# A change to a kernel

A Trainium2 kernel in raw Bass. Each change is traced through the code before it is run; then its result is given, and at the end why.

## The inputs

From the reference program:

~~~python
kernel_name = 'mk_decoder_postln_d1_seqx_r4_4fc5f6'
~~~

The reference program's inputs, by name, type and shape:

~~~text
x: float32 [2, 512, 1024]
ctx_4096: float32 [2, 1024, 1024]
L0_attn_wq: float32 [4096, 1024]
L0_attn_wk: float32 [1024, 1024]
L0_attn_wv: float32 [1024, 1024]
L0_attn_wo: float32 [1024, 4096]
L0_xattn_x1_scale: float32 [1]
L0_xattn_x1_zp: float32 [1]
L0_xattn_x2_scale: float32 [1]
L0_xattn_x2_zp: float32 [1]
L0_ffn_w_gate: float32 [2752, 1024]
L0_ffn_w_up: float32 [2752, 1024]
L0_ffn_w_down: float32 [1024, 2752]
~~~

## The kernel

This version passes the check below. Parts that the changes do not touch are left out, as marked.

~~~python
from contextlib import ExitStack
import concourse.bass as bass
from concourse import mybir
F32 = mybir.dt.float32
F32R = mybir.dt.float32r
BF16 = mybir.dt.bfloat16
U32 = mybir.dt.uint32
U8 = mybir.dt.uint8
I32 = mybir.dt.int32
ALU = mybir.AluOpType
ACT = mybir.ActivationFunctionType
AX_X = mybir.AxisListType.X
P = 128
BATCH, SEQ, DM = 2, 512, 1024
TOK = BATCH * SEQ
TILES = TOK // P
TPB = SEQ // P
DC = DM // P
HQ, HKV, HD = 32, 8, 128
GROUP = HQ // HKV
UNITS = GROUP * BATCH
# ... lines 22 to 41 left out
QUADS = (HQ + 2 * HKV) // 2
KH = DC // 2
# ... lines 44 to 52 left out
FIRST_SLOT = 5
G1, G2, G3, G4, G5, G6, G7 = range(7)
G_FIRST, G_LAST = 2, FC - 2
def wait(engine, semaphore, count):
    if not isinstance(count, int) or count > 0:
        engine.wait_ge(semaphore, count)
def build(nc, x_rows, x_cols, w_att, ctx_rows, x1_scale, x1_zp, x2_scale, x2_zp, w_gu, w_down, out):
    with ExitStack() as stack:
        def sem(name):
            return stack.enter_context(nc.semaphore(name))
# ... lines 63 to 73 left out
        ident_bf = place("ident_bf", [P, P], BF16)
# ... lines 75 to 150 left out
        x_q = place("x_q", [P, 2, DM], BF16, at_t + 8192)
        x2_whole = place("x2_whole", [P, DC, P], F32, at_t + 20480)
        ctx_sum = place("ctx_sum", [P, BATCH, DM], F32, at_r4 + 32768)
        x_qt = place("x_qt", [P, 2, DC, P], BF16, at_r4 + 40960)
        at_x = xo_at[PA11]
        xt_h = place("xt_h", [P, DC, TOK], F32R, at_x)
        xt_l = place("xt_l", [P, DC, TOK], F32R, at_x + 32768)
# ... lines 158 to 168 left out
        xb_h = place("xb_h", [P, DC, SEQ], F32R, fast(48))
        xb_l = place("xb_l", [P, DC, SEQ], F32R, fast(64))
# ... lines 171 to 175 left out
        xb_raw = place("xb_raw", [P, DC, SEQ], F32, fast(144 - 8))
# ... lines 177 to 205 left out
        def bank(i):
            return ps[:, i, :]
# ... lines 208 to 255 left out
        exp_done = sem("exp_done")
        inverted = sem("inverted")
        p_normed = sem("p_normed")
        pt_done = sem("pt_done")
        p_high = sem("p_high")
        p_low = sem("p_low")
        p_masked = sem("p_masked")
        pv_done = sem("pv_done")
        o_high = sem("o_high")
        o_low = sem("o_low")
        wo_done = sem("wo_done")
        y_added = sem("y_added")
        ctx_loaded = [sem("ctx_loaded0"), sem("ctx_loaded1")]
        ctx_scaled = sem("ctx_scaled")
        ctx_rounded = sem("ctx_rounded")
        ctx_quant = sem("ctx_quant")
        sum_done = sem("sum_done")
        sum_ready = sem("sum_ready")
        ln_step = [sem(f"ln_step{k}") for k in range(3)]
        ln_var = [sem(f"ln_var{k}") for k in range(3)]
        ln_root = [sem(f"ln_root{k}") for k in range(3)]
        ln_scale = [sem(f"ln_scale{k}") for k in range(3)]
        ln_done = [sem(f"ln_done{k}") for k in range(3)]
        x_scaled_done = sem("x_scaled_done")
# ... lines 280 to 286 stand in the diff
        x1_moved = sem("x1_moved")
        cross_done = sem("cross_done")
        cross_added = sem("cross_added")
        x2_turned = sem("x2_turned")
        x2_copied = sem("x2_copied")
        x2_low = sem("x2_low")
        sizes_ready = sem("sizes_ready")
        sample_loaded = sem("sample_loaded")
        size_step = sem("size_step")
        fr_loaded = [sem("fr_loaded0"), sem("fr_loaded1")]
        fu_made = sem("fu_made")
        fu_checked = sem("fu_checked")
        fu_added = sem("fu_added")
        fu_kept = [sem("fu_kept0"), sem("fu_kept1")]
        misfit_found = sem("misfit_found")
        misfit_row = sem("misfit_row")
        misfit_sum = sem("misfit_sum")
        path_chosen = sem("path_chosen")
        stored = sem("stored")
        one_path = [sem(f"one_path{k}") for k in range(38)]
        of_fast = iter(one_path)
        x2_kept = next(of_fast)
        x2_back = [next(of_fast), next(of_fast)]
# ... lines 310 to 363 left out
        k_rows = nc.dram_tensor("k_rows", (HKV, BATCH, P, SEQ), F32).ap()
        v_rows = nc.dram_tensor("v_rows", (HKV, BATCH, P, SEQ), F32).ap()
        q_rows = nc.dram_tensor("q_rows", (HKV, GROUP, BATCH, P, SEQ), F32).ap()
        wo_high = nc.dram_tensor("wo_high", (HKV + 1, GROUP, P, DM), F32).ap()
        wo_low = nc.dram_tensor("wo_low", (HKV + 1, GROUP, P, DM), F32).ap()
# ... lines 369 to 372 left out
        def contexts(g, j, first, last):
            if not first and not last and j in (1, 3):
                return [(g * 2 + (j // 2 - 2), j // 2, g)]
            if last and 1 <= j <= 4:
                k = 2 * (HKV - 2) + j - 1
# ... lines 378 to 449 left out
        OUT_BLOCKS = HKV * 2 * TILES
# ... lines 451 to 453 left out
        u_dn = nc.dram_tensor("u_dn", (FC + 3, P, DM), BF16).ap()
        x2_rows = nc.dram_tensor("x2_rows", (TILES, P, DM), F32).ap()
        def is_down(s):
            return s >= EARLY_GU if s < EARLY else (s - EARLY) % UNITS >= 6
        def size_of(s):
            return 2 if is_down(s) else s % 2
        def tile_of(g, s, gu, dn, gu_lead=0, lead=0):
            if s < EARLY:
                return dn[FC - EARLY_D + s - EARLY_GU + lead] if is_down(s) else gu[FC - 1 + gu_lead, s]
            j = s - EARLY
            if is_down(s):
                return dn[g * 2 + (j - 8 + lead)]
            return gu[g * 3 + (j // 2 - 3 + gu_lead), j % 2]
        def place_of(s):
            return s % 2 + (2 if s >= EARLY else 0)
        def unit_at(s):
            return f_down[place_of(s)] if is_down(s) else f_unit[place_of(s)]
        def early_tile(n, k):
            if n < UNITS_FROM or n >= UNITS_FROM + len(EARLY_STEPS) or k not in EARLY_STEPS[n - UNITS_FROM]:
                return None
            before = EARLY_STEPS[:n - UNITS_FROM]
            return sum(len(steps) for steps in before) + EARLY_STEPS[n - UNITS_FROM].index(k)
# ... lines 476 to 481 stand in the diff
        U_STEPS = 2
        def g_count(n):
            return n - (G_FIRST - 1)
        def g_at(n, k):
            if isinstance(n, int) and n == G_LAST:
                return n * 7 - 15 + (G1, G6, G2, G7, G4, G5, None, G3).index(k) + 1
            if isinstance(n, int) and n == G_LAST - 1 and k == G3:
                return g_at(G_LAST, G5) + 1
            if isinstance(n, int) and n == G_FIRST and k != G3:
                return (G1, G6, G2, G7, G5, G4).index(k) + 1
            return n * 7 + ((G1, G6, None, G2, G7, G5, G4).index(k) - 14 if k != G3 else -5)
        def s_count(n, k):
            return n * 4 + (k + 1 - 4 * G_FIRST)
        S3_SLOT, S2_SLOT, S1_SLOT, S4_SLOT = range(4)
        def sum_place(parity, k):
            return {S3_SLOT: parity, S2_SLOT: 2, S1_SLOT: 3, S4_SLOT: 4 + parity}[k]
        def g_bank(n, k):
            first = 4 if n % 2 == 0 else 0
            return bank(first + {G1: 0, G2: 0, G6: 1, G7: 1, G5: 2, G3: 2, G4: 3}[k])
        def g_weight(parity, k):
            if k in (G1, G2, G4):
                half = 0 if k == G1 else 1
# ... lines 504 to 536 left out
        def _(sp):
            def quad_source(n, row):
                if n < HKV:
                    return w_att[2 * n % HKV + row, n // (HKV // 2)]
                head = 2 * (n - HKV) + row
                return w_att[head // GROUP, 2 + head % GROUP]
            def quad_rows(n, row, b):
                if n < HKV:
                    return (k_rows, v_rows)[n // (HKV // 2)][2 * n % HKV + row, b]
                head = 2 * (n - HKV) + row
# ... lines 547 to 624 left out
            def slot(g, j, first, last):
# ... lines 626 to 645 left out
                if not first and j in (0, 2):
                    if last:
                        for odd in range(2):
                            load_context(2 * (HKV - 2) + j + odd, odd)
# ... lines 650 to 701 left out
                        keep_head(head // GROUP, head % GROUP + e, e, head + e + 1)
                        if head + 2 < HQ:
                            load_head((head + 2) // GROUP, (head + 2) % GROUP + e, e, None)
            keep_tile(None, EARLY - 1)
            for j in range(UNITS):
                slot(0, j, True, False)
            wait_kept(QUADS)
            for j in range(UNITS):
                slot(1, j, False, False)
            with sp.Fori(2, HKV - 1) as g:
                for j in range(UNITS):
                    slot(g, j, False, False)
            for j in range(UNITS):
                slot(HKV - 1, j, False, True)
            def load_chunk(n, e):
                for i in range(2):
                    sp.dma_start(plain(gq[e][:, i, :]), u_gu[n + 10, i]).then_inc(gq_loaded[e], 16)
            def load_next(n, e):
                sp.wait_ge(g_done, g_at(n - 2, G4))
                sp.wait_ge(ws_made, s_count(n, S4_SLOT) - 8)
                load_chunk(n, e)
            def keep_x2(t):
                sp.wait_ge(ln_done[1], t + 1)
# ... lines 725 to 731 stand in the diff
            path = choose(sp)
# ... lines 733 to 738 stand in the diff
                        sp.wait_ge(x2_turned, t)
                        sp.wait_ge(x2_kept, 16 * (t + 1))
                        load_chunk(e, e)
                sp.wait_ge(x2_kept, 16 * TILES)
                sp.wait_ge(whole_done, 7)
                load_chunk(2, 0)
                sp.wait_ge(whole_done, 9)
                load_chunk(3, 1)
                sp.wait_ge(early_added, 4)
                sp.wait_ge(u_product, EARLY_UNITS)
                with sp.Fori(2, D_NEAR + 2) as r:
                    for odd in range(2):
                        load_next(r * 2 + odd, odd)
                    load_down(r - 2)
                with sp.Fori(D_NEAR + 2, G_LAST // 2) as r:
                    for odd in range(2):
                        load_next(r * 2 + odd, odd)
                load_next(G_LAST, 0)
                sp.wait_ge(g_done, g_at(G_LAST, G2))
                for c in range(D_NEAR, FC - 1):
                    sp.dma_start(d_far[:, c - D_NEAR, :], u_dn[c + 3]).then_inc(ud_late[(c - D_NEAR) // 8], 16)
                sp.dma_start(d_far[P - REST:P, FC - 1 - D_NEAR, :], u_dn[FC - 1 + 3][0:REST, :]).then_inc(ud_late[1], 16)
                sp.dma_start(d_far[0:P - REST, FC - 1 - D_NEAR, :], u_dn[FC - 1 + 3][REST:P, :]).then_inc(ud_late[1], 16)
                sp.wait_ge(g_done, g_at(G_LAST, G4))
                for t in range(TILES):
                    sp.dma_start(rows2[:, t, :], x2_rows[t]).then_inc(x2_back[t // TPB], 16)
                for t in range(TILES):
                    sp.wait_ge(ln_done[2], t + 1)
# ... lines 767 to 772 stand in the diff
                    for i in range(2):
                        sp.wait_ge(f_low, c * 2 + (i - 1))
                        sp.dma_start(w_raw[:, i, :], w_gu[c, i]).then_inc(f_loaded[i], 16)
                for part in range(2):
                    for i in range(2):
                        if part == 0:
                            sp.wait_ge(f_low, 2 * FC - 1 + i)
                        else:
                            sp.wait_ge(d_low, FC - 1 + i)
                        sp.dma_start(w_raw[:, i, :], w_down[i]).then_inc(d_loaded[i], 16)
                    with sp.Fori(1, FC // 2) as c:
                        for i in range(2):
                            sp.wait_ge(d_low, c * 2 + (part * FC + i - 1))
                            sp.dma_start(w_raw[:, i, :], w_down[c * 2 + i]).then_inc(d_loaded[i], 16)
                for t in range(TILES):
                    sp.wait_ge(rows_done, t + 1)
                    sp.dma_start(out[t], resid[:, t, :]).then_inc(stored, 16)
                sp.wait_ge(stored, 16 * TILES)
        @block.tensor
        def _(pe):
            def plain_product(k, x_block, into, w, start, stop):
                xh, xl = x_operand(x_block)
                pe.wait_ge(w_low, block_count(0, w))
# ... lines 796 to 854 left out
            def turn_probs(g, j):
# ... lines 856 to 860 left out
                wait(pe, p_low, n)
# ... lines 862 to 864 left out
            def values(g, j):
# ... lines 866 to 879 left out
                last.then_inc(pv_done, 1)
            def turn_values(g, b):
                pe.wait_ge(v_loaded, g * BATCH * 16 + (b * 16 + 16))
                wait(pe, p_low, g * UNITS + b * GROUP)
# ... lines 884 to 910 left out
            def out_tile(t):
                if t == TPB:
                    pe.wait_ge(o_low, HKV * UNITS)
# ... lines 914 to 917 left out
            def slot_of(g, j, first, last):
                early = first and j < 6
                scores(g, j)
                if early:
                    for event in SLOT_PRODUCTS[j]:
                        product(*late_product(event))
                else:
                    out_slot(g, j, 0, last)
                if not first or j >= 2:
                    values(g, j - 2)
                if not first or j >= 1:
                    turn_probs(g, j - 1)
                if not early:
                    out_slot(g, j, 1, last)
                if j % GROUP == 0:
                    turn_values(g, j // GROUP)
            def sum_context(b, half):
                pe.wait_ge(ctx_quant, (b + 1) * KC)
                pe.wait_ge(cur_copied, HKV * UNITS)
                pe.wait_ge(merged, HKV * UNITS)
                wait(pe, sum_ready, b)
                for c in range(KC):
                    last = pe.matmul(bank(2 + half), ones_bf[:, :],
# ... lines 941 to 957 stand in the diff
                    pe.wait_ge(sum_ready, 1)
                    pe.wait_ge(path_chosen, 1)
                wait(pe, shift_ready, t)
                for c in range(KC):
                    last = pe.matmul(bank(5)[:, 0:1], x_qt[:, t % 2, c, :], ones_bf[:, 0:1],
                                     start=(c == 0), stop=(c == KC - 1))
                last.then_inc(rows_summed, 1)
                wait(pe, cross_added, t)
                for half in range(NH):
                    for c in range(KC):
                        last = pe.matmul(bank(half), x_qt[:, t % 2, c, :],
                                         ctx_quantised((t // TPB) * KC + c)[:, half * HALF:(half + 1) * HALF],
                                         start=(c == 0), stop=(c == KC - 1))
                last.then_inc(cross_done, 1)
            def turn_x2(t, general):
                pe.wait_ge(ln_done[1], t + 1)
                wait(pe, x2_copied, t if general else min(t, TPB))
                if not general:
                    wait(pe, x2_taken, t - TPB)
                if t == 0:
                    pe.wait_ge(sum_ready, BATCH)
                for c in range(DC):
                    last = pe.transpose(bank(2 + c // 4)[:, (c % 4) * P:(c % 4 + 1) * P],
                                        resid[:, t, c * P:(c + 1) * P], ident[:, :])
                last.then_inc(x2_turned, 1)
            def slot(i, general=False):
                if i + 2 < TILES:
# ... lines 985 to 992 stand in the diff
            plain_product(1, X11, 7, PS1, True, False)
            plain_product(2, X12, 1, PA11, True, False)
            plain_product(3, X12, 6, PS1, True, False)
            plain_product(4, X21, 0, PA12, False, True)
            plain_product(5, X21, 7, PA22, False, True)
            plain_product(6, X22, 1, PA12, False, True)
            plain_product(7, X22, 6, PA22, False, True)
            for i in FIRST_ORDER:
                product(1, i, True)
            with pe.Fori(1, HQ // 4 + 1) as r:
                for odd in range(2):
                    for i in PRODUCTS:
                        product(r * 2 + odd, i)
            for n in range(HQ // 2 + HEADS_FROM, QUADS - 2):
                for i in PRODUCTS:
                    product(n, i)
            pe.wait_ge(consts, CONSTS)
            for j in range(UNITS):
                slot_of(0, j, True, False)
            with pe.Fori(1, HKV - 1) as g:
                for j in range(UNITS):
                    slot_of(g, j, False, False)
            g = HKV - 1
# ... lines 1016 to 1029 left out
            for i in range(2, FIRST_SLOT):
# ... lines 1031 to 1093 left out
            def gate_up(pair, m):
# ... lines 1095 to 1099 left out
                for k in range(2):
                    w = 2 * i + k
                    for c in range(DC):
# ... lines 1103 to 1107 left out
                        last = pe.matmul(dst, wl, xt_h[:, c, rows], start=False, stop=(c == DC - 1))
# ... lines 1109 to 1114 left out
                    for half in range(NH):
                        if start:
                            if part == 0 and t == 0 and half == 0:
                                pe.wait_ge(v_done, 2 * FC)
                            if part == 1:
                                pe.wait_ge(dn_left if half == 0 else dn_right, t + 1)
                        cols = slice(half * HALF, (half + 1) * HALF)
                        pe.matmul(bank(t * NH + half), rows, w_h[:, slot, cols], start=start, stop=False)
                        last = pe.matmul(bank(t * NH + half), rows, w_l[:, slot, cols], start=False, stop=stop)
                    if stop:
                        last.then_inc(down_done, 1)
                if not stop:
                    last.then_inc(d_used, 1)
            path = choose(pe)
            with pe.If(path == 0):
                for i in range(FIRST_SLOT, TILES + 2):
                    slot(i)
                pe.wait_ge(y_added, OUT_BLOCKS)
                pe.wait_ge(x2_low, TPB)
                pe.wait_ge(gq_loaded[0], 32)
                first_half(6, gq[0][:, 0, :])
                first_half(7, gq[0][:, 1, :])
                slot(TILES + 2)
# ... lines 1138 to 1144 stand in the diff
                first_half(5, gq[1][:, 1, :])
                slot(TILES + 4)
                pe.wait_ge(cross_added, TILES)
                pe.wait_ge(jw_loaded, 16)
                first_half(0, jw)
                left_rest(4, gq[1][:, 0, :], 3)
                left_rest(5, gq[1][:, 1, :], 4)
                left_rest(0, jw, 5)
                pe.wait_ge(x2_taken, TPB)
                pe.wait_ge(t_low, 10)
                pe.wait_ge(u_silu, C0_LEFT + 1)
                right_product(6, gq[0][:, 0, :])
                pe.wait_ge(u_product, C0_LEFT + 1)
                right_product(7, gq[0][:, 1, :])
                right_product(2, gq[1][:, 0, :])
                right_product(3, gq[1][:, 1, :])
                pe.wait_ge(t_low, 11)
                pe.wait_ge(x2_taken, TPB + 1)
                chunk_of(2, 0, 64)
                chunk_of(3, 1, 64)
                with pe.Fori(2, G_LAST // 2 - 1) as r:
                    for odd in range(2):
                        chunk_of(r * 2 + odd, odd, r * 32 + 32)
                for n in (G_LAST - 2, G_LAST - 1):
                    chunk_of(n, n % 2, n // 2 * 32 + 32)
                n = G_LAST
                chunk_products(n, 0, n // 2 * 32 + 32, [(k, n, 0) for k in (G1, G6, G2, G7, G4, G5)] + [(G3, n - 1, 1)])
                pe.wait_ge(u_silu, left(n - 1) + 1)
                right_product(0, jw)
                chunk_products(n, 0, 0, [(G3, n, 0)])
                for t in range(2):
                    down_tile(t, t, True)
                with pe.Fori(1, TILES // 2) as r:
                    for k in range(2):
                        down_tile(r * 2 + k, k, False)
            with pe.Else():
# ... lines 1181 to 1187 stand in the diff
                for m in range(4):
                    gate_up(0, m)
                with pe.Fori(1, PAIRS) as pair:
                    for m in range(4):
                        gate_up(pair, m)
                for part in range(2):
                    off = part * (FC % 4)
                    for c in range(2):
                        down(part, c, (c + off) % 4, c == 0, False)
                    with pe.Fori(0, DN_TURNS) as r:
                        for k in range(4):
                            down(part, r * 4 + (2 + k), (2 + k + off) % 4, False, False)
                    for c in range(FC - 4, FC):
                        down(part, c, (c + off) % 4, False, c == FC - 1)
        @block.scalar
        def _(act):
            def x_split(block, c):
                x_arrived(act, block, c)
                act.activation(chunk(x_operand(block)[0], c), x_raw(block, c), ACT.Copy).then_inc(x_high, 1)
            def x_sum_split(i, c):
                act.wait_ge(x_sum, c + 1 if i == PS1 else KH + 3 * c + 1 + (PS3, PS2, PA22).index(i))
                act.activation(chunk(xo_h[i], c), chunk(xf_l[i], c), ACT.Copy).then_inc(x_high, 1)
            def plain_block(i, row, half, part):
                act.wait_ge(first_raw[part], 16)
                act.activation(wb_h[i][:, :], a_block(0, row, half), ACT.Copy).then_inc(w_high, 1)
            def plain_copy(k, into, dst):
                act.wait_ge(prod_done, 5 + k)
                act.activation(dst[:, :], bank(into), ACT.Copy).then_inc(c1_done, 1)
            def block_high(n, r, odd, i):
# ... lines 1217 to 1221 left out
                act.activation(wb_h[i][:, :], weight_source(odd, i), ACT.Copy).then_inc(w_high, 1)
            def first_sum(n):
                act.wait_ge(prod_done, product_count(n, PA11))
                act.wait_ge(c11_kept, n * 16)
                act.activation(c_1[:, :], prod_ps[PA11], ACT.Copy).then_inc(c1_done, 1)
            def first_corner(n):
                act.wait_ge(prod_done, product_count(n, PA12))
                act.wait_ge(sums_done, corner_count(n, S_3))
                act.activation(c_1[:, :], prod_ps[PA12], ACT.Copy).then_inc(c1_done, 1)
# ... lines 1231 to 1239 left out
            def query_high(g, j):
# ... lines 1241 to 1243 left out
                act.activation(q_h[:, j % 2, :], q_raw[:, :], ACT.Copy).then_inc(q_high, 1)
            def key_high(g, b):
                act.wait_ge(k_loaded, g * BATCH * 16 + (b * 16 + 16))
                wait(act, scores_done, g * UNITS + (b - 1) * GROUP)
                act.activation(k_h[b % BATCH][:, :], k_raw[:, :], ACT.Copy).then_inc(k_high, 1)
            def value_high(g, b):
                act.wait_ge(vt_done, g * BATCH + (b + 1))
                wait(act, pv_done, g * UNITS + (b - 1) * GROUP)
                act.activation(v_h[b][:, :, :], qt(turn_ps), ACT.Copy).then_inc(v_high, 1)
            def copy_current(g, j):
# ... lines 1254 to 1256 left out
                act.activation(prob[:, j % 2, 1:TPB, :], score_ps[:, 1:TPB, P:2 * P], ACT.Copy).then_inc(cur_copied, 1)
# ... lines 1258 to 1265 left out
            def probs_high(g, j):
# ... lines 1267 to 1269 left out
                act.activation(pt_h[:, :, :], qt(turn_ps), ACT.Copy).then_inc(p_high, 1)
            def sums_high(g, j):
                n = g * UNITS + j
                par, b, h = unit(j)
                act.wait_ge(pv_done, n + 1)
# ... lines 1275 to 1279 left out
                act.activation(o_h[b][:, h, :], o_ps, ACT.Copy).then_inc(o_high, 1)
            def head_high(n, e):
# ... lines 1282 to 1289 left out
                act.activation(wp_h[e][:, :], wp_raw[e][:, :], ACT.Copy).then_inc(wp_high, 1)
            def make_tile(g, s):
# ... lines 1292 to 1298 left out
                act.activation(unit_at(s)[:, :], f_raw[place_of(s)][:, :], ACT.Copy, scale=param(INV_G + size_of(s))).then_inc(fu_made, 1)
# ... lines 1300 to 1397 left out
                    query_high(0, 0)
            act.wait_ge(fu_kept[0], 16 * EARLY // 2)
            for j in range(UNITS):
                slot_of(0, j, True, False)
            with act.Fori(1, HKV - 1) as g:
                for j in range(UNITS):
                    slot_of(g, j, False, False)
            for j in range(UNITS):
                slot_of(HKV - 1, j, False, True)
            def root(k, t):
                act.wait_ge(ln_var[k], t + 1)
                act.activation(ln_of(k, t)[:, 15:16], ln_of(k, t)[:, 14:15], ACT.Sqrt).then_inc(ln_root[k], 1)
            def normed(k, t):
                act.wait_ge(ln_scale[k], t + 1)
                x = rows2 if k == 2 else resid
                act.activation(x[:, t, :], x[:, t, :], ACT.Identity, bias=ln_of(k, t)[:, 20:21],
                               scale=ln_of(k, t)[:, 19:20]).then_inc(ln_done[k], 1)
            def scale_rows(t):
                act.wait_ge(ln_done[0], t + 1)
                if t == 0:
                    act.wait_ge(misfit_row, 1)
                    for e in range(2):
                        act.wait_ge(fu_kept[e], 16 * U_TILES // 2)
# ... lines 1421 to 1431 stand in the diff
                act.activation(shift[:, t % 2, :], bank(5)[:, 0:1], ACT.Copy, scale=param(NZ2S)).then_inc(shift_ready, 1)
            def columns_high(t):
                act.wait_ge(x2_turned, t + 1)
                if t == 0:
                    act.wait_ge(ctx_quant, BATCH * KC)
                act.activation(xt_h[:, :, t * P:(t + 1) * P], ps[:, 2:4, :].rearrange("p a (c q) -> p (a c) q", q=P),
                               ACT.Copy)
            def columns_whole(t):
                wait(act, x2_low, t)
                act.activation(x2_whole[:, :, :], ps[:, 2:4, :].rearrange("p a (c q) -> p (a c) q", q=P),
                               ACT.Copy).then_inc(x2_copied, 1)
            def left_high(t):
                act.wait_ge(x2_turned, t + 1)
                if t == 0:
                    act.wait_ge(ctx_quant, BATCH * KC)
                act.activation(xb_h[:, :, t * P:(t + 1) * P], ps[:, 2:4, :].rearrange("p a (c q) -> p (a c) q", q=P),
                               ACT.Copy)
            def left_whole(t):
                act.activation(xb_raw[:, :, t * P:(t + 1) * P], ps[:, 2:4, :].rearrange("p a (c q) -> p (a c) q", q=P),
                               ACT.Copy).then_inc(x2_copied, 1)
            def right_high(t):
                act.wait_ge(x2_turned, t + 1)
                cols = slice((t - TPB) * P, (t - TPB + 1) * P)
                act.activation(x22_h[:, :, cols], bank(3).rearrange("p (c q) -> p c q", q=P), ACT.Copy).then_inc(x22_high, 1)
            def mixed_high(t, of, to, n, made):
                cols = slice((t - TPB) * P, (t - TPB + 1) * P)
                act.wait_ge(t_made, (t - TPB) * 4 + made)
                act.activation(t_h[:, to * KH:(to + n) * KH, cols], t_f[:, of * KH:(of + n) * KH, cols], ACT.Copy).then_inc(t_high, 1)
            def keep_early(k, source):
                act.wait_ge(half_done, k + 1)
                if k == 0:
                    act.wait_ge(x_quant, TILES)
                dst = early[:, k, :] if k < 4 else c_j[:, :]
                act.activation(dst, bank(source), ACT.Copy).then_inc(early_kept, 1)
            def fast_slot(i):
                t = i - 5
                if i < TILES + 4:
                    root(1, i - 4)
                if i < TILES + 1:
                    normed(0, i - 1)
                if t < TPB:
                    left_high(t)
                else:
                    right_high(t)
                if i < TILES + 3:
# ... lines 1477 to 1484 stand in the diff
                if i == TILES + 4:
                    keep_early(2, 4)
                    keep_early(3, 5)
                if t < TPB:
                    left_whole(t)
                    if i < TILES:
                        root(0, i)
                    normed(1, i - 4)
                    return
                if i < TILES + 4:
                    normed(1, i - 4)
# ... lines 1496 to 1502 stand in the diff
            def slot(i):
                if 4 <= i < TILES + 4:
                    root(1, i - 4)
                if 1 <= i < TILES + 1:
                    normed(0, i - 1)
                if 5 <= i < TILES + 5:
                    columns_high(i - 5)
                if 3 <= i < TILES + 3:
# ... lines 1511 to 1518 stand in the diff
                    root(0, i)
                if 4 <= i < TILES + 4:
                    normed(1, i - 4)
            g = HKV - 1
            sums_high(g, 6)
            probs_high(g, 7)
            slot(0)
            sums_high(g, 7)
            for i in range(1, FIRST_SLOT):
                slot(i)
            def unit_silu(u, e, source):
                wait(act, u_signed, u - 1)
                act.activation(u_act[:, e, :], source, ACT.Silu, scale=param(SIZE_G128)).then_inc(u_silu, 1)
            def joined_silu(u, e, source):
                wait(act, u_signed, u - 1)
                act.activation(u_act[P - REST:P, e, :], source[0:REST, :], ACT.Silu,
                               scale=param(SIZE_G128)[0:REST, :]).then_inc(u_silu, 1)
            def unit_size(u, e):
                act.wait_ge(u_product, u + 1)
                act.activation(u_size[:, e, :], u_val[:, e, :], ACT.Abs)
                act.activation(u_act[:, e, :], u_val[:, e, :], ACT.Sign).then_inc(u_sized, 1)
            def unit_store(u, e, c, b):
# ... lines 1541 to 1546 left out
            def early_units():
                act.wait_ge(whole_done, 1)
                act.wait_ge(cross_done, TILES)
# ... lines 1550 to 1569 left out
            def keep_p1(n, parity):
                act.wait_ge(g_done, g_at(n, G1))
                wait(act, u3_made, g_count(n) - 1)
                act.activation(c_p1[:, :], g_bank(parity, G1), ACT.Copy).then_inc(p1_kept, 1)
# ... lines 1574 to 1633 left out
            def gate_act_pair(pair, last):
                for m in range(4):
                    gate_act(pair, m)
                    if m >= 2 and not last:
                        for i in range(2):
                            act.wait_ge(f_loaded[i], pair * 32 + (32 + 16 * (m - 2) + 16))
                            act.activation(w_h[:, 2 * (m - 2) + i, :], w_raw[:, i, :], ACT.Copy).then_inc(f_high, 1)
            def down_high(part, c, i, slot, fresh):
# ... lines 1642 to 1651 left out
                act.activation(w_h[:, slot, :], w_raw[:, i, :], ACT.Copy).then_inc(d_high, 1)
# ... lines 1653 to 1656 left out
            def copy_left(part, t):
# ... lines 1658 to 1660 left out
                act.activation(dn_v[:, t, 0:HALF], bank(t * NH), ACT.Copy).then_inc(dn_left, 1)
# ... lines 1662 to 1665 left out
            with act.If(path == 0):
                for i in range(FIRST_SLOT, TILES + 5):
# ... lines 1668 to 1688 left out
            with act.Else():
                for i in range(FIRST_SLOT, TILES + 5):
                    slot(i)
                act.wait_ge(wo_done, OUT_BLOCKS)
                for c in range(2):
                    for i in range(2):
                        act.wait_ge(f_loaded[i], c * 16 + 16)
                        act.activation(w_h[:, 2 * c + i, :], w_raw[:, i, :], ACT.Copy).then_inc(f_high, 1)
# ... lines 1697 to 1719 left out
        def _(pool):
# ... lines 1721 to 1735 left out
            pool.tensor_copy(ident_bf[:, :], ident[:, :]).then_inc(consts, 1)
# ... lines 1737 to 1756 left out
            def mask_probs(g, j):
                n = g * UNITS + j
                pool.wait_ge(p_low, n + 1)
                wait(pool, pv_done, n)
# ... lines 1761 to 1782 left out
            for i in PRODUCTS:
                behind(2, 0, i)
            with pool.Fori(1, HQ // 4 + 1) as r:
                for odd in range(2):
                    for i in PRODUCTS:
                        behind(r * 2 + (odd + 1), 1 - odd, i)
                        if i in (PS2, PA22):
                            head_low(r * 2 + odd, int(i == PA22))
            for n in range(HQ // 2 + HEADS_FROM, QUADS - 4):
                for i in PRODUCTS:
                    behind(n + 1, (n + 1) % 2, i)
            for n in range(QUADS - 4, QUADS - 2):
                for i in PRODUCTS:
                    behind(n + 1, (n + 1) % 2, i)
                if n == QUADS - 4:
                    key_low(0, 0)
                    query_low(0, 0)
            for j in range(UNITS):
                slot_of(0, j, True, False)
            with pool.Fori(1, HKV - 1) as g:
                for j in range(UNITS):
                    slot_of(g, j, False, False)
            for j in range(UNITS):
# ... lines 1806 to 1812 stand in the diff
                cols = slice((t - TPB) * P, (t - TPB + 1) * P)
                pool.wait_ge(t_high, (t - TPB) * 3 + high)
                pool.wait_ge(t_made, (t - TPB) * 4 + made)
                pool.tensor_tensor(t_l[:, of * KH:(of + n) * KH, cols], t_f[:, of * KH:(of + n) * KH, cols],
                                   plain(t_h[:, to * KH:(to + n) * KH, cols]), ALU.subtract).then_inc(t_low, 1)
            def slot(i, general):
                if not general and 6 <= i < TPB + 6:
                    cols = slice((i - 6) * P, (i - 5) * P)
                    pool.wait_ge(x2_copied, i - 5)
                    pool.tensor_tensor(xb_l[:, :, cols], xb_raw[:, :, cols], plain(xb_h[:, :, cols]),
                                       ALU.subtract).then_inc(x2_low, 1)
                if not general and TPB + 6 <= i < TILES + 6:
                    t = i - 6
                    mixed_low(t, T1L, T1H, 1, 1, 2)
                    mixed_low(t, T2L, T2H, 1, 2, 4)
                    if t < TILES - 1:
                        mixed_low(t, T3L, T3H, 2, 3, 4)
                if general and 6 <= i < LOW_BY_POOL + 6:
                    rows = slice((i - 6) * P, (i - 5) * P)
                    pool.wait_ge(x2_copied, i - 5)
                    pool.tensor_tensor(xt_l[:, :, rows], x2_whole[:, :, :], xt_h[:, :, rows].bitcast(F32),
                                       ALU.subtract).then_inc(x2_low, 1)
                if 2 <= i < TILES + 2:
# ... lines 1836 to 1845 left out
            mask_probs(HKV - 1, 7)
            for i in range(2, FIRST_SLOT + 1):
                quantise_rows(i - 2)
                slot(i, False)
            def rest_of_slots(end, general):
                for i in range(FIRST_SLOT + 1, end):
# ... lines 1852 to 1914 left out
            with pool.Else():
                rest_of_slots(max(LOW_BY_POOL + 6, TILES + 3), True)
                pool.wait_ge(cross_done, TILES)
# ... lines 1918 to 1930 left out
        def _(dve):
# ... lines 1932 to 2032 left out
            def probs_low(g, j):
                dve.wait_ge(p_high, g * UNITS + (j + 1))
                dve.tensor_tensor(pt_l[:, :, :], qt(turn_ps), plain(pt_h[:, :, :]), ALU.subtract).then_inc(p_low, 1)
# ... lines 2036 to 2183 left out
            with dve.Fori(1, HKV - 1) as g:
                for j in range(UNITS):
                    slot_of(g, j, False, False)
            for j in range(UNITS):
                slot_of(HKV - 1, j, False, True)
# ... lines 2189 to 2230 left out
            def cross_add(t):
                dve.wait_ge(cross_done, t + 1)
# ... lines 2233 to 2245 left out
            def mix_columns(t):
                s = t - TPB
                cols = slice(s * P, (s + 1) * P)
                raw1, raw2 = xb_raw[:, 0:KH, cols], xb_raw[:, KH:DC, cols]
# ... lines 2250 to 2303 left out
            g = HKV - 1
# ... lines 2305 to 2313 left out
            for i in range(1, FIRST_SLOT):
# ... lines 2315 to 2332 left out
                                         scalar=param(SIZE_U)[REST:P, :], in1=u_act[P - REST:P, e, :],
                                         op0=ALU.mult, op1=ALU.mult).then_inc(u_product, 1)
            def unit_truncate(u, e):
                sizes = u_size[:, e, :]
                def then(k, instruction):
                    instruction.then_inc(u_step, 1)
                    dve.wait_ge(u_step, u * U_STEPS + k)
                dve.wait_ge(u_sized, u + 1)
                halves = sizes.bitcast(U32)
                then(1, dve.tensor_scalar(sizes, sizes, 0.25, HALVES - 0.25, ALU.max, ALU.add))
                then(2, dve.tensor_scalar(halves, halves, 1, 1, ALU.logical_shift_right, ALU.logical_shift_left))
                dve.scalar_tensor_tensor(out=sizes, in0=sizes, scalar=HALVES, in1=u_act[:, e, :], op0=ALU.subtract,
                                         op1=ALU.mult).then_inc(u_signed, 1)
            def early_add(k, source):
                whole = {0: 6, 1: 7, 2: 8, 3: 9, 4: 10}[k]
                dst = early[:, k, :] if k < 4 else c_j[:, :]
                dve.wait_ge(whole_done, whole)
                dve.wait_ge(early_kept, k + 1)
                dve.tensor_tensor(dst, bank(source), dst, ALU.add).then_inc(early_added, 1)
            def early_units():
                dve.wait_ge(whole_done, 2)
                dve.wait_ge(cross_done, TILES)
                dve.wait_ge(x1_columns, TILES)
# ... lines 2356 to 2362 stand in the diff
                early_add(0, 6)
                early_add(1, 7)
                unit_truncate(J_LEFT, 0)
                dve.wait_ge(early_added, 2)
                unit_product(C0_RIGHT, 1, early[:, 1, :])
                early_add(2, 2)
                early_add(3, 3)
                unit_truncate(C0_RIGHT, 1)
                dve.wait_ge(early_added, 4)
                unit_product(C1_RIGHT, 0, early[:, 3, :])
            def second_sum2(n, parity):
                dve.wait_ge(g_done, g_at(n, G6))
                dve.wait_ge(p1_kept, g_count(n))
                wait(dve, u_silu, right(n) - 3)
                dve.tensor_tensor(c_u2[:, parity, :], g_bank(parity, G6), c_p1[:, :], ALU.add).then_inc(u2_made, 1)
            def third_sum2(n, parity):
                dve.wait_ge(g_done, g_at(n, G7))
                dve.tensor_tensor(c_u3[:, :], g_bank(parity, G7), c_p1[:, :], ALU.add).then_inc(u3_made, 1)
            def right_up(n, parity, dst):
                dve.wait_ge(g_done, g_at(n, G5))
                dve.wait_ge(u3_made, g_count(n))
                dve.tensor_tensor(dst[:, :], g_bank(parity, G5), c_u3[:, :], ALU.add).then_inc(up_right, 1)
            def left_up(n, parity, dst):
# ... lines 2386 to 2501 left out
            with dve.If(path == 0):
                for i in range(FIRST_SLOT, TILES + 5):
# ... lines 2504 to 2526 left out
            with dve.Else():
                for i in range(FIRST_SLOT, TILES + 5):
# ... lines 2529 to 2541 left out
def kernel(x, ctx_4096, L0_attn_wq, L0_attn_wk, L0_attn_wv, L0_attn_wo, L0_xattn_x1_scale, L0_xattn_x1_zp,
# ... lines 2543 to 2549 left out
    def by_depth(w):
        n = w.shape[0] // P
        return w.reshape(n, P, DC, P).transpose(0, 3, 2, 1).reshape(n, P, DM)
    q_tiles = by_depth(wq).reshape(HKV, GROUP, P, DM)
    k_tiles = by_depth(wk).reshape(HKV, 1, P, DM)
    v_tiles = by_depth(wv).reshape(HKV, 1, P, DM)
    o_tiles = wo.T.reshape(HKV, GROUP, P, DM)
    pad = ((0, FC * P - FFN), (0, 0))
    arrays = {
        "x_rows": x.reshape(TILES, P, DM),
        "x_cols": x.reshape(TOK, DM).T.reshape(DC, P, TOK),
# ... lines 2561 to 2576 left out
~~~

## The check

Each version is built for the chip and then run in the instruction-level simulator with its race detector on. The run must end, and the outputs must be finite and agree with the reference within bounds. A version can fail by a data race, a semaphore race, a deadlock, NaN or inf, wrong values, a read of memory that it has not written, or a refusal by the build. The simulator fills memory that was never written with NaN and refuses most reads of bytes that still belong to an earlier tile.

## Change 1, to the kernel above

~~~diff
--- before.py
+++ after.py
@@ -280,7 +280,6 @@
         x_rounded = sem("x_rounded")
         x_quant = sem("x_quant")
         xq_turned = sem("xq_turned")
-        xq_ready = sem("xq_ready")
         rows_summed = sem("rows_summed")
         shift_ready = sem("shift_ready")
         x1_columns = sem("x1_columns")
@@ -476,6 +475,7 @@
         def param(i):
             return prm[:, i:i + 1]
         CONSTS = 10
+        XQ_DMA = 16 * 8
         DN_TURNS = (FC - 6) // 4
         assert FC % 4 == 2 and DN_TURNS == TPB
         PAIRS = FC // 2
@@ -725,7 +725,16 @@
                 sp.dma_start(x2_rows[t], resid[:, t, :]).then_inc(x2_kept, 16)
             def load_down(c):
                 sp.dma_start(d_near[:, c, :], u_dn[c + 3]).then_inc(ud_loaded, 16)
+            def turn_rows(t):
+                sp.wait_ge(x_quant, t + 1)
+                if t == 0:
+                    sp.wait_ge(pv_done, HKV * UNITS)
+                wait(sp, cross_done, t - 1)
+                for c in range(DC):
+                    sp.dma_start(x_qt[:, t % 2, c, :], x_q[:, t % 2, c * P:(c + 1) * P], transpose=True).then_inc(xq_turned, 16)
             keep_tile(HKV - 1, EARLY + UNITS - 1)
+            for t in range(FIRST_SLOT - 1):
+                turn_rows(t)
             sp.wait_ge(wo_done, OUT_BLOCKS)
             for e in range(2):
                 sp.wait_ge(fu_kept[e], 16 * U_TILES // 2)
@@ -733,6 +742,8 @@
             with sp.If(path == 0):
                 sp.dma_start(plain(jw[:, :]), u_gu[FC - 1 + 10, 0]).then_inc(jw_loaded, 16)
                 for t in range(TILES):
+                    if t + FIRST_SLOT - 1 < TILES:
+                        turn_rows(t + FIRST_SLOT - 1)
                     keep_x2(t)
                     if t in (2, 4):
                         e = t // 2 - 1
@@ -767,6 +778,8 @@
                     sp.dma_start(out[t], rows2[:, t, :]).then_inc(stored, 16)
                 sp.wait_ge(stored, 16 * TILES)
             with sp.Else():
+                for t in range(FIRST_SLOT - 1, TILES):
+                    turn_rows(t)
                 for i in range(2):
                     sp.dma_start(w_raw[:, i, :], w_gu[0, i]).then_inc(f_loaded[i], 16)
                 with sp.Fori(1, FC) as c:
@@ -941,17 +954,8 @@
                                      ctx_quantised(b * KC + c)[:, half * HALF:(half + 1) * HALF],
                                      start=(c == 0), stop=(c == KC - 1))
                 last.then_inc(sum_done, 1)
-            turned_bf = bank(4).bitcast(BF16)
-            def turn_quantised(t):
-                pe.wait_ge(x_quant, t + 1)
-                if t == 0:
-                    pe.wait_ge(p_low, HKV * UNITS)
-                wait(pe, xq_ready, t)
-                for c in range(DC):
-                    last = pe.transpose(turned_bf[:, c * P:(c + 1) * P], x_q[:, t % 2, c * P:(c + 1) * P], ident_bf[:, :])
-                last.then_inc(xq_turned, 1)
             def cross(t):
-                pe.wait_ge(xq_ready, t + 1)
+                pe.wait_ge(xq_turned, t * XQ_DMA + XQ_DMA)
                 if t == 0:
                     pe.wait_ge(o_low, HKV * UNITS)
                     pe.wait_ge(y_added, OUT_BLOCKS - 12)
@@ -985,8 +989,6 @@
                     out_tile(i + 2)
                 if 5 <= i < TILES + 5:
                     turn_x2(i - 5, general)
-                if 2 <= i < TILES + 2:
-                    turn_quantised(i - 2)
                 if 3 <= i < TILES + 3:
                     cross(i - 3)
             plain_product(0, X11, 0, PA11, True, False)
@@ -1138,7 +1140,7 @@
                 left_rest(6, gq[0][:, 0, :], 1)
                 left_rest(7, gq[0][:, 1, :], 2)
                 slot(TILES + 3)
-                pe.wait_ge(xq_ready, TILES)
+                pe.wait_ge(p_low, HKV * UNITS)
                 pe.wait_ge(shift_ready, TILES)
                 pe.wait_ge(gq_loaded[1], 32)
                 first_half(4, gq[1][:, 0, :])
@@ -1181,7 +1183,7 @@
                 for i in range(FIRST_SLOT, TILES + 5):
                     slot(i, True)
                 pe.wait_ge(y_added, OUT_BLOCKS)
-                pe.wait_ge(xq_ready, TILES)
+                pe.wait_ge(p_low, HKV * UNITS)
                 pe.wait_ge(shift_ready, TILES)
                 pe.wait_ge(cross_added, TILES)
                 pe.wait_ge(x2_low, TILES)
@@ -1421,11 +1423,6 @@
                 wait(act, x_quant, t - 1)
                 act.activation(x_scaled[:, t % 2, :], resid[:, t, :], ACT.Relu,
                                bias=param(Z1), scale=param(R1)).then_inc(x_scaled_done, 1)
-            def copy_turned(t):
-                act.wait_ge(xq_turned, t + 1)
-                wait(act, cross_done, t - 1)
-                act.activation(x_qt[:, t % 2], bank(4).bitcast(BF16).rearrange("p (c q) -> p c q", c=DC),
-                               ACT.Copy).then_inc(xq_ready, 1)
             def row_shift(t):
                 act.wait_ge(rows_summed, t + 1)
                 wait(act, x1_moved, t - 1)
@@ -1477,8 +1474,6 @@
                     row_shift(i - 3)
                 if i < TILES + 1:
                     scale_rows(i - 1)
-                if i < TILES + 2:
-                    copy_turned(i - 2)
                 if i == TILES + 2:
                     keep_early(0, 6)
                     keep_early(1, 7)
@@ -1496,7 +1491,7 @@
                 mixed_high(t, T1L, T1H, 1, 1)
                 mixed_high(t, T2L, T2H, 1, 2)
                 if i == TILES + 4:
-                    act.wait_ge(xq_turned, TILES)
+                    act.wait_ge(xq_turned, TILES * XQ_DMA)
                     keep_early(4, 0)
                     act.activation(ln[:, 0, 21:22], ln[:, 0, 20:21], ACT.Silu)
                 mixed_high(t, T3L, T3H, 2, 4)
@@ -1511,8 +1506,6 @@
                     row_shift(i - 3)
                 if 1 <= i < TILES + 1:
                     scale_rows(i - 1)
-                if 2 <= i < TILES + 2:
-                    copy_turned(i - 2)
                 if 5 <= i < TILES + 5:
                     columns_whole(i - 5)
                 if i < TILES:
@@ -1806,7 +1799,7 @@
                 slot_of(HKV - 1, j, False, True)
             def quantise_rows(t):
                 pool.wait_ge(x_rounded, t + 1)
-                wait(pool, xq_turned, t - 1)
+                wait(pool, xq_turned, (t - 1) * XQ_DMA)
                 pool.tensor_scalar(x_q[:, t % 2, :], x_scaled[:, t % 2, :], 1.0, -(ROUND + CENTRE), ALU.mult,
                                    ALU.add).then_inc(x_quant, 1)
             def mixed_low(t, of, to, n, high, made):
@@ -2356,7 +2349,7 @@
                 unit_product(C0_LEFT, 0, bank(7))
                 dve.wait_ge(whole_done, 4)
                 unit_product(C1_LEFT, 1, bank(5))
-                dve.wait_ge(xq_turned, TILES)
+                dve.wait_ge(xq_turned, TILES * XQ_DMA)
                 unit_truncate(C0_LEFT, 0)
                 joined_product(J_LEFT, 0, bank(0))
                 unit_truncate(C1_LEFT, 1)
~~~

### Trace

1. The hunks, in order:
 - Semaphore `xq_ready` is removed.
 - `XQ_DMA = 16 * 8` is added, which is 128.
 - SP gets `turn_rows(t)`: eight transposing DMAs from `x_q[:, t % 2]` into `x_qt[:, t % 2]`, each adding 16 to `xq_turned`. It is called for t = 0..3 after the last `keep_tile`.
 - On path 0, `turn_rows(t + 4)` comes before `keep_x2(t)`. On the Else path, t = 4..7 come before the `w_raw` loads.
 - PE loses `turn_quantised` (bank 4), and `cross(t)` waits `xq_turned >= 128t + 128`.
 - Two PE waits on `xq_ready` become `p_low >= HKV * UNITS`.
 - ACT loses `copy_turned`; its `xq_turned` wait becomes `TILES * XQ_DMA`.
 - Pool's `quantise_rows` waits `(t - 1) * XQ_DMA`.
 - DVE waits `TILES * XQ_DMA`.

2. Operand legality. Each DMA moves a [128, 128] BF16 block from SBUF to SBUF and is issued from SP. The Trainium skill's DMA page asks for HWDGE, an SBUF destination, a 2-byte dtype, partitions in multiples of 16 and 32-byte alignment. Blocks start 256 bytes apart inside `x_qt`, whose base offset is `at_r4 + 40960`; `at_r4` is defined in lines left out. In the printed lines only SP issues transposes, so no second transposing stream appears there.

3. Shape of the result. The old path put chunk c transposed at columns c*P of bank 4, then copied it to `x_qt[:, t % 2, c]`. The new DMA writes the transpose of the same chunk to the same place. `cross` reads `x_qt[:, t % 2, c, :]` as before, so the values agree once the data has landed.

4. Count per tile. DC = 1024/128 = 8, and eight DMAs at 16 give 128. Tile t brings the total to 128(t+1). The last total is 1024 = `TILES * XQ_DMA`. The constants agree.

5. Does SP deadlock before the branch? `turn_rows(3)` needs `x_quant >= 4` and `cross_done >= 2`. Pool runs `quantise_rows(0..3)` for i = 2..5. PE runs `cross(0)` and `cross(1)` in slots 3 and 4, both before its branch. ACT's `scale_rows(0)` waits for `fu_kept`, whose last DMA `keep_tile(HKV - 1, EARLY + UNITS - 1)` precedes `turn_rows(0)`. No printed cycle arises. The source of `path_chosen` is left out.

6. On path 0, `turn_rows(4)` needs `cross_done >= 3`, which is `cross(2)` in slot 5, and `turn_rows(7)` needs `cross(5)` in slot 8. The `keep_x2` calls behind them wait on `ln_done[1]`, and the gate/up chunk loads at t = 2 and t = 4 come after `keep_x2(2)` and `keep_x2(4)`. The printed slots 5 to 8 wait on none of those loads, so this closes as a delay. On the Else path the first `w_raw` load waits for tile 7, and ACT consumes `f_loaded` only after slots up to 12, so there is no cycle there either.

7. Reuse of `x_qt`. `turn_rows(t)` overwrites half t % 2 after `cross_done >= t - 1`, meaning `cross(t - 2)` has finished. That covers the previous reader of the half. The first write waits for `pv_done` and `x_quant >= 1`; the earlier tenant of that region stands in lines left out.

8. Removed bank 4 traffic. ACT's `copy_turned` was its reader and PE's transpose its writer. Later users of bank 4 need `turn_ps`-style reads to be over, and the new `p_low >= HKV * UNITS` wait names DVE's last such read in `probs_low`. That the remaining waits cover the bank is plausible from these lines.

9. How many tiles may be in flight on `xq_turned`? Tile 0's eight DMAs are issued after `x_quant >= 1`. Pool's `quantise_rows(1)` waits `wait(pool, xq_turned, 0)`, which the helper drops, so `x_quant` reaches 2 without tile 0 being turned. `turn_rows(1)` then waits `x_quant >= 2` and `wait(sp, cross_done, 0)`, also dropped. SP therefore issues tile 1's eight DMAs while tile 0's may still be moving. Sixteen DMAs share one semaphore.

10. Which waits look at an intermediate total? `cross(0)` waits `xq_turned >= 128`, and `quantise_rows(2)` waits `(2 - 1) * 128 = 128`. Both mean "tile 0 landed". Can 128 be reached otherwise? The Trainium skill's DMA page says that completion is not FIFO per issuing engine, that each SDMA engine posts its own +1, and that two DMAs in flight on one semaphore let a wait pass before the earlier one has landed. For example, tile 0 may stand at 120 while 8 increments from tile 1 fill the count.

11. Does a later tile regain order? Take t = 4. `turn_rows(4)` needs `x_quant >= 5`. `quantise_rows(4)` needs `xq_turned >= 384`, meant as tiles 0..2. `cross_done >= 3` covers `cross(2)`, which again waited only for 384. Nothing requires tile 3's DMAs (total 512) to finish before tile 4 starts. `cross(3)` waits for 512, which tile 4's increments can help meet. At t = 7 the same holds between tiles 6 and 7; only the waits for 1024 are exact, because all increments are needed there.

12. Could SP's issue order close it? SP waits on no `xq_turned` value at all, and the skill gives no completion order within a queue. The neighbouring `gq_loaded[e]` and `fr_loaded` use one semaphore per parity, whereas `xq_turned` is single. The question stays open in every printed line.

13. Consequence in data. If `quantise_rows(2)` passes early it overwrites `x_q[:, 0]` while a tile 0 transpose reads it, and `cross(0)` may read `x_qt` blocks that have not landed. Both accesses rest on the same ambiguous count, so the semaphore race comes ahead of the data race.

14. Weighing. The counts, shapes and progress hold. The fault is that 128, 256, up to 896 on `xq_turned` can be met by increments of two tiles' DMAs. A race detector judging order rather than timing should report this first. A plain data race on `x_q` or `x_qt` is second, and a hardware-rule refusal or a space conflict in unseen lines is less likely. The forecast is a semaphore race.

Verdict before the run: it fails with a semaphore race (chance of passing: 13 in 100).

### Result

The version failed with a semaphore race.

~~~text
SemaphoreRace: PE (I-4255) waits for semaphore $192 xq_turned >= 128, which can be met by SP (I-1078) (incremented it to 16), SP (I-1079) (incremented it to 32), SP (I-1080) (incremented it to 48), SP (I-1081) (incremented it to 64), SP (I-1082) (incremented it to 80), SP (I-1083) (incremented it to 96), SP (I-1084) (incremented it to 112), SP (I-1085) (incremented it to 128) and also by SP (I-1079) (incremented it to 32), SP (I-1080) (incremented it to 48), SP (I-1081) (incremented it to 64), SP (I-1082) (incremented it to 80), SP (I-1083) (incremented it to 96), SP (I-1084) (incremented it to 112), SP (I-1085) (incremented it to 128), SP (I-1087) (incremented it to 144): on hardware the wait may pass after either.
~~~

## Trying a fix

Steps 9 to 11 found this fault: PE's `xq_turned >= 128` is tile 0's wait in `cross(0)`. SP I-1078 to I-1085 are its eight DMAs; I-1087, tile 1's first, can replace I-1078's 16. A repair must give the two tiles in flight separate counts, by parity.

~~~diff
--- before.py
+++ after.py
@@ -280,5 +280,5 @@
         x_rounded = sem("x_rounded")
         x_quant = sem("x_quant")
-        xq_turned = sem("xq_turned")
+        xq_turned = [sem("xq_turned0"), sem("xq_turned1")]
         rows_summed = sem("rows_summed")
         shift_ready = sem("shift_ready")
@@ -732,5 +732,5 @@
                 wait(sp, cross_done, t - 1)
                 for c in range(DC):
-                    sp.dma_start(x_qt[:, t % 2, c, :], x_q[:, t % 2, c * P:(c + 1) * P], transpose=True).then_inc(xq_turned, 16)
+                    sp.dma_start(x_qt[:, t % 2, c, :], x_q[:, t % 2, c * P:(c + 1) * P], transpose=True).then_inc(xq_turned[t % 2], 16)
             keep_tile(HKV - 1, EARLY + UNITS - 1)
             for t in range(FIRST_SLOT - 1):
@@ -956,5 +956,5 @@
                 last.then_inc(sum_done, 1)
             def cross(t):
-                pe.wait_ge(xq_turned, t * XQ_DMA + XQ_DMA)
+                pe.wait_ge(xq_turned[t % 2], (t // 2 + 1) * XQ_DMA)
                 if t == 0:
                     pe.wait_ge(o_low, HKV * UNITS)
@@ -1492,5 +1492,6 @@
                 mixed_high(t, T2L, T2H, 1, 2)
                 if i == TILES + 4:
-                    act.wait_ge(xq_turned, TILES * XQ_DMA)
+                    for e in range(2):
+                        act.wait_ge(xq_turned[e], TILES // 2 * XQ_DMA)
                     keep_early(4, 0)
                     act.activation(ln[:, 0, 21:22], ln[:, 0, 20:21], ACT.Silu)
@@ -1800,5 +1801,5 @@
             def quantise_rows(t):
                 pool.wait_ge(x_rounded, t + 1)
-                wait(pool, xq_turned, (t - 1) * XQ_DMA)
+                wait(pool, xq_turned[t % 2], t // 2 * XQ_DMA)
                 pool.tensor_scalar(x_q[:, t % 2, :], x_scaled[:, t % 2, :], 1.0, -(ROUND + CENTRE), ALU.mult,
                                    ALU.add).then_inc(x_quant, 1)
@@ -2350,5 +2351,6 @@
                 dve.wait_ge(whole_done, 4)
                 unit_product(C1_LEFT, 1, bank(5))
-                dve.wait_ge(xq_turned, TILES * XQ_DMA)
+                for e in range(2):
+                    dve.wait_ge(xq_turned[e], TILES // 2 * XQ_DMA)
                 unit_truncate(C0_LEFT, 0)
                 joined_product(J_LEFT, 0, bank(0))
~~~

Tile t + 2 adds to tile t's semaphore only after `cross_done >= t + 1` and `x_quant >= t + 3`, hence after the PE and Pool waits for tile t. Each parity ends at 512, and `xq_ready` left room for the added semaphore. The risk is a hidden second fault: ACT lost `copy_turned`'s waits, and bank 4 or the memory of `x_q` and `x_qt` may have other users in left-out lines. Chance of passing: 57 in 100.

The patched version passed the check.

The run confirms that the semaphore race is gone and that no second fault shows in the check; the patched version was not run on a chip. The patch cures the fault: each count now belongs to one tile in flight, and tiles of opposite parity may still overlap. It costs one more semaphore. Separate counts were not the only possible repair, as the try put it: a wait on SP for tile t's full total before tile t + 1 is issued would also order the increments, but it would take that overlap away. The forecast's risk about bank 4 and the memory of `x_q` and `x_qt` rested on left-out lines.

## Why change 1 failed

The deciding rule, stated in the Trainium skill's DMA page and applied by the message, is that DMAs of one issuing engine need not complete in order, so a partial count shared by DMAs in flight names no particular DMA. Before the change, `turn_quantised` ended with one `last.then_inc(xq_turned, 1)` per tile on PE, whose transposes complete in program order, so `t + 1` named tile t.

The results on a chip could be wrong too: the skill page reports stale reads on trn2 from such sharing, though this kernel was not run there.

The trace in hindsight. The forecast was right, by the right cause. Steps 9 and 10 decided it: the dropped zero-count waits put tiles 0 and 1 in flight together, and the wait for 128 is the one the message names. Step 12 left open a question that the rule cited in step 10 already answers: SP's issue order does not protect the count. Within one SDMA engine a DMA's semaphore increment does land after that engine's earlier writes, but nothing orders one engine against another. Step 13's second fault, `x_q` overwritten or `x_qt` read too early, is not in the patched version, where `quantise_rows(2)` waits `xq_turned[0] >= 128`, which only tile 0 can supply. Step 2's alignment, step 7's earlier tenant and step 8's cover of bank 4 rested on left-out lines; the passing run supports them in the simulator only.

To carry over. When engine work counted by one semaphore is moved to DMAs, look at each wait for a partial total, on the first trips, where zero-count waits are dropped, and on the later ones. Every increment that the wait does not count must be ordered after the wait or after all the increments that it counts. If one is ordered after neither, that total does not show that the earlier tile has landed.
